# A change to a kernel

A Trainium2 kernel in raw Bass. Each change is traced through the code before it is run; then its result is given, and at the end why.

## The inputs

From the reference program:

~~~python
kernel_name = 'mk_dlrm_tower_d1_rec_r8_7b6139'
~~~

The reference program's inputs, by name, type and shape:

~~~text
dense_ctx: float32 [512, 16]
ids: int32 [512, 39]
tbl_0: float32 [12500, 16]
tbl_1: float32 [1250, 16]
tbl_2: float32 [1250, 16]
tbl_3: float32 [1250, 16]
tbl_4: float32 [1250, 16]
tbl_5: float32 [1250, 16]
tbl_6: float32 [125000, 16]
tbl_7: float32 [1000, 16]
tbl_8: float32 [1250, 16]
tbl_9: float32 [12500, 16]
tbl_10: float32 [1250, 16]
tbl_11: float32 [125000, 16]
tbl_12: float32 [1000, 16]
tbl_13: float32 [125000, 16]
tbl_14: float32 [1000, 16]
tbl_15: float32 [12500, 16]
tbl_16: float32 [12500, 16]
tbl_17: float32 [125000, 16]
tbl_18: float32 [1000, 16]
tbl_19: float32 [125000, 16]
tbl_20: float32 [1250, 16]
tbl_21: float32 [1250, 16]
tbl_22: float32 [1000, 16]
tbl_23: float32 [1000, 16]
tbl_24: float32 [125000, 16]
tbl_25: float32 [12500, 16]
tbl_26: float32 [125000, 16]
tbl_27: float32 [12500, 16]
tbl_28: float32 [1250, 16]
tbl_29: float32 [125000, 16]
tbl_30: float32 [1250, 16]
tbl_31: float32 [12500, 16]
tbl_32: float32 [125000, 16]
tbl_33: float32 [1250, 16]
tbl_34: float32 [125000, 16]
tbl_35: float32 [125000, 16]
tbl_36: float32 [1250, 16]
tbl_37: float32 [1000, 16]
tbl_38: float32 [125000, 16]
W_top1: float32 [400, 512]
b_top1: float32 [512]
W_top2: float32 [512, 256]
b_top2: float32 [256]
W_top3: float32 [256, 1]
L0_rec_W0: float32 [128, 1521]
L0_rec_b0: float32 [128]
L0_rec_W1: float32 [128, 4992]
L0_rec_b1: float32 [128]
L0_rec_W2: float32 [128, 4992]
L0_rec_b2: float32 [128]
~~~

## The kernel

This version passes the check below.

~~~python
from contextlib import ExitStack
import concourse.bass as bass
from concourse import mybir
F32 = mybir.dt.float32
F32R = mybir.dt.float32r
I32 = mybir.dt.int32
U32 = mybir.dt.uint32
ALU = mybir.AluOpType
ACT = mybir.ActivationFunctionType
AX = mybir.AxisListType
P = 128
B, NF, D, H = 512, 39, 16, 128
CH = B // P
SPC = 4
STEPS = CH * SPC
N = B * D // STEPS
BS = N // D
JL, KL = 8, 16
NJ = 5
ND = (NF + 1) // 2
DPT = P // NF
NT0 = -(-ND // DPT)
NK1 = H // KL
ROWS_X0 = NF + ND - 1
JLAST = NF - (NJ - 1) * JL
GB = P // D
GRP = N // P
NG = NF + 1
L0_UNITS = [(t, min(2, NT0 - t)) for t in range(0, NT0, 2)]
def l0_rows(t):
    return NF * min(DPT, ND - DPT * t)
A_UNITS = [(J, K) for K in (0, 2) for J in range(NJ)]
B_UNITS = [(J, K) for K in (4, 6) for J in range(NJ)]
UNITS = ([("A", u) for u in A_UNITS] + [("B", u) for u in B_UNITS])
L0_FIRST = 7
for n_, u_ in enumerate(L0_UNITS):
    UNITS.insert(L0_FIRST + 2 * n_, ("L0", u_))
NU = len(UNITS)
L0_ALL = [i for i, (kind, _) in enumerate(UNITS) if kind == "L0"]
L0_LAST = L0_ALL[-1]
A_LAST = max(i for i, (kind, _) in enumerate(UNITS) if kind == "A")
B_FIRST = min(i for i, (kind, _) in enumerate(UNITS) if kind == "B")
SPLIT_MORE = [i for i in range(0, NU, 2) if i not in L0_ALL] + [21]
SPLIT_LESS = [i for i in SPLIT_MORE if i not in (16, 21)]
def is_split(i, q):
    return i in (SPLIT_MORE if q % SPC < 2 else SPLIT_LESS)
def units_before(q, split):
    return sum(is_split(i, step) == split for step in range(q) for i in range(NU))
SPLIT_PER_CHUNK = units_before(SPC, True)
WHOLE_PER_CHUNK = units_before(SPC, False)
RING_W = 4
RING_F = 2
RING_S = 3
assert SPLIT_PER_CHUNK % RING_S == 0 and SPLIT_PER_CHUNK % RING_F == 0 and WHOLE_PER_CHUNK % RING_W == 0
class Step:
    def __init__(self, c, q, has_next=True):
        self.c, self.q, self.has_next = c, q, has_next
        self.static = isinstance(c, int)
    def count(self, per_step, const):
        return self.c * (SPC * per_step) + (per_step * self.q + const)
    def units(self):
        if self.q == -1:
            return L0_ALL
        rest = [i for i in range(NU) if i not in L0_ALL]
        if not self.has_next:
            return rest
        if self.static and self.c * SPC + self.q == 0:
            return L0_ALL + rest
        return list(range(NU))
    def place(self, i, split, through=0):
        order = self.units()
        upto = order if i is None else order[:order.index(i) + through]
        before = sum(is_split(u, self.q) == split for u in upto)
        if self.q == -1:
            return before, before
        per = SPLIT_PER_CHUNK if split else WHOLE_PER_CHUNK
        const = before + units_before(self.q, split) + sum(is_split(u, -1) == split for u in L0_ALL)
        return self.c * per + const, const
    def done(self, i, split):
        return self.place(i, split, 1)[0]
def wait(eng, sem, value):
    if isinstance(value, int) and value <= 0:
        return
    eng.wait_ge(sem, value)
def build(nc, dense_ctx, ids, tables, w_top1, b_top1, w_top2, b_top2, w_top3, w0, b0, w1, b1, w2, b2,
          ident_in, mask_in, out):
    ctx = ExitStack()
    with ctx:
        def sb(name, shape, dt=F32):
            return ctx.enter_context(nc.sbuf_tensor(name, shape, dt))
        def ps(name):
            return ctx.enter_context(nc.psum_tensor(name, [P, 512], F32))
        def sem(name):
            return ctx.enter_context(nc.semaphore(name))
        x0_dram = nc.dram_tensor("x0_scratch", [ROWS_X0, B * D], F32).ap()
        x1_dram = nc.dram_tensor("x1_scratch", [STEPS, H, N], F32).ap()
        l1_split, l1_whole = ([(u[0], u[1] + m) for i, (kind, u) in enumerate(UNITS) if kind != "L0"
                               and split in (is_split(i, 0), is_split(i, 2)) for m in range(2)]
                              for split in (True, False))
        l1_split.sort(key=lambda t: t[0] == NJ - 1)
        l1_whole.sort(key=lambda t: t[0] == NJ - 1)
        w1_head = sb("w1_head", [P, len(l1_split), H], F32R)
        w1_tail = sb("w1_tail", [P, len(l1_split), H], F32R)
        w1_whole = sb("w1_whole", [P, len(l1_whole), H])
        w0_tiles = sb("w0_tiles", [P, NT0, H])
        w2_tiles = sb("w2_tiles", [P, NF, H])
        ident = sb("ident", [P, P])
        mask = sb("mask", [P, GB])
        bias = sb("bias", [P, 3])
        bias16 = sb("bias16", [P, 1])
        bias_top = sb("bias_top", [P, 6])
        wt3 = sb("wt3", [P, 2])
        g_sum = sb("g_sum", [P, NG, P])
        raw = g_sum[:, 0:NF, :].rearrange("p a b -> p (a b)")
        rep_j = sb("rep_j", [P, 2, NJ, N])
        rep_l0 = sb("rep_l0", [P, 1 + NT0, N])
        rep_x1 = sb("rep_x1", [P, NK1, N])
        z_whole = sb("z_whole", [P, RING_W, 2, N])
        z_bytes = z_whole[:].rearrange("p r t n -> p (r t n)")
        w0_raw = z_bytes[:, 0:NF * NF]
        w0_sym = z_bytes[:, 2048:2048 + ND * NF].rearrange("p (d j) -> p d j", d=ND)
        z_full = sb("z_full", [P, RING_F, 2, N])
        z_head = sb("z_head", [P, RING_S, 2, N], F32R)
        z_tail = sb("z_tail", [P, RING_S, 2, N], F32R)
        idx = sb("idx", [P, NF], I32)
        emb = sb("emb", [P, NF, D])
        x0_sb = sb("x0_sb", [P, P * D])
        x0_p = sb("x0_p", [P, CH * GRP, NF])
        x0_blk = sb("x0_blk", [P, GRP, NG, GB])
        x1_sb = sb("x1_sb", [P, N])
        x2_sb = sb("x2_sb", [P, N])
        x2_p = sb("x2_p", [P, GRP, H])
        z0 = sb("z0", [P, B])
        z1 = sb("z1", [P, B])
        wt1 = rep_j[:, 0, 0:4, :]
        wt2 = rep_l0[:].rearrange("p a n -> p (a n)")[:, 0:4 * 256].rearrange("p (t m) -> p t m", t=4)
        dense = rep_l0[:, 2, 0:CH * 16].rearrange("p (c f) -> p c f", c=CH)
        dense_t = rep_l0[0:16, 3]
        h1 = rep_x1[:, 0:4, :]
        h2 = rep_x1[:, 4:6, :]
        z2 = rep_x1[:, 6, :]
        y_sb = x1_sb[0:1, :]
        acc1 = [ps("acc1_even"), ps("acc1_odd")]
        acc0 = ps("acc0")
        turn_x2_ps = ps("turn_x2")
        turn_x0 = ps("turn_x0")
        g_ps = [ps("g_even"), ps("g_odd")]
        z2_ps = ps("z2_ps")
        h1_ps = [acc1[0], acc0, turn_x0, acc1[1]]
        ld_const, ld_w0, ld_w1, ld_w2, ld_top = sem("ld_const"), sem("ld_w0"), sem("ld_w1"), sem("ld_w2"), sem("ld_top")
        ld_dense = sem("ld_dense")
        ld_idx, gathered = sem("ld_idx"), sem("gathered")
        x0_stored, x1_stored = sem("x0_stored"), sem("x1_stored")
        first_stored, ld_first = sem("first_stored"), sem("ld_first")
        ld_rep_j = [sem("ld_rep_j_even"), sem("ld_rep_j_odd")]
        ld_rep_l0, ld_x1_a, ld_x1_b = sem("ld_rep_l0"), sem("ld_x1_a"), sem("ld_x1_b")
        out_stored = sem("out_stored")
        sp_passed, pe_passed, pool_passed = sem("sp_passed"), sem("pe_passed"), sem("pool_passed")
        w0_staged, w_turned, w_copied, w_tailed = (sem("w0_staged"), sem("w_turned"),
                                                              sem("w_copied"), sem("w_tailed"))
        b2_scaled = sem("b2_scaled")
        whole_ready, whole_used = sem("whole_ready"), sem("whole_used")
        full_ready, head_ready, tail_ready, split_used = (sem("full_ready"), sem("head_ready"), sem("tail_ready"),
                                                          sem("split_used"))
        x1_made, x2_made, z0_made = sem("x1_made"), sem("x2_made"), sem("z0_made")
        emb_turned, x0_made, x0_zeroed, x0_turned, x0p_made = (sem("emb_turned"), sem("x0_made"), sem("x0_zeroed"),
                                                               sem("x0_turned"), sem("x0p_made"))
        blk_ones, blk_made, x2_turned, x2p_made = sem("blk_ones"), sem("blk_made"), sem("x2_turned"), sem("x2p_made")
        g_summed, g_made, z1_made, z2_summed, z2_made = (sem("g_summed"), sem("g_made"), sem("z1_made"),
                                                         sem("z2_summed"), sem("z2_made"))
        dense_turned, dense_made = sem("dense_turned"), sem("dense_made")
        h1_summed, h1_made, h2_summed, h2_made, y_summed, y_made = (
            sem("h1_summed"), sem("h1_made"), sem("h2_summed"), sem("h2_made"), sem("y_summed"), sem("y_made"))
        w1_view = raw.rearrange("h (j k) -> h j k", j=NF).rearrange("h j (l g) -> h j l g", g=NK1)
        turns = []
        def w1_source(J, K):
            return w1_view[:, J * JL:min(J * JL + JL, NF), :, K]
        for a, b_ in ((0, 4), (4, NT0 - 1), (NT0 - 1, NT0)):
            srcs = [w0_sym[:, DPT * t:min(DPT * t + DPT, ND), :].rearrange("p d j -> p (d j)") for t in range(a, b_)]
            turns.append((srcs, l0_rows(a), "w0", a))
        for kind, tiles in (("split", l1_split), ("whole", l1_whole)):
            a = 0
            while a < len(tiles):
                rows = JLAST * KL if tiles[a][0] == NJ - 1 else P
                b_ = a
                while b_ < len(tiles) and b_ - a < 4 and (tiles[b_][0] == NJ - 1) == (rows < P):
                    b_ += 1
                turns.append(([w1_source(*t) for t in tiles[a:b_]], rows, kind, a))
                a = b_
        last_w1_turn = len(turns)
        for a in range(0, NF, 4):
            js = list(range(a, min(a + 4, NF)))
            turns.append(([raw[:, j * H:(j + 1) * H] for j in js], P, "w2", a))
        turn_bank = [turn_x2_ps, g_ps[0], g_ps[1], z2_ps]
        first_bank = [turn_x2_ps, g_ps[0], g_ps[1], turn_x0]
        splits_upto = [sum(t[2] == "split" for t in turns[:g + 1]) for g in range(len(turns))]
        def turn_dst(kind, rows, a, n):
            dst = {"w0": w0_tiles, "split": w1_head, "whole": w1_whole, "w2": w2_tiles}[kind]
            return dst[0:rows, a:a + n, :]
        PE_TURN_X2, PE_G = 5, (9, 11, 13, 15)
        PE_EMB = (3, 8, 13, 18)
        PE_X0P = {3: (7, 12, 17), 4: (7,)}
        PE_DENSE = 10
        PE_Z2 = 19
        Z2_PER_UNIT = 3
        PE_Z2_END = PE_Z2 + -(-NF // Z2_PER_UNIT) - NU
        TAIL_LAG = 2
        DVE_LAG = 5
        LAG = 2
        def x0p_part(q, n):
            return PE_X0P[q].index(n) + (0 if q == 3 else len(PE_X0P[3]))
        def used(eng, st, i):
            split = is_split(i, st.q)
            wait(eng, split_used if split else whole_used, st.done(i, split))
        def k_rows(J):
            return JLAST * KL if J == NJ - 1 else P
        block = ctx.enter_context(nc.Block())
        @block.sync
        def _(sp):
            def settle():
                sp.sem_inc(sp_passed, 1)
            sp.dma_start(ident[:], ident_in).then_inc(ld_const, 16)
            sp.dma_start(mask[:], mask_in).then_inc(ld_const, 16)
            for i, b_ in enumerate((b0, b1, b2)):
                sp.dma_start(bias[:, i:i + 1], b_.rearrange("(p o) -> p o", o=1)).then_inc(ld_const, 16)
            sp.dma_start(w0_raw, w0).then_inc(ld_w0, 16)
            sp.dma_start(raw, w1).then_inc(ld_w1, 16)
            def store_x0(c, cols, semaphore):
                dst = bass.ds(c * (P * D) + cols.start, cols.stop - cols.start)
                sp.dma_start(x0_dram[0:NF, dst], x0_sb[0:NF, cols]).then_inc(semaphore, 16)
                sp.dma_start(x0_dram[NF:ROWS_X0, dst], x0_sb[0:ROWS_X0 - NF, cols]).then_inc(semaphore, 16)
            def load_rep_j(st):
                settle()
                cols = bass.ds(st.count(N, 0), N)
                for J in range(NJ):
                    src = x0_dram[J * JL:(J + 1) * JL, cols].unsqueeze(1).to_broadcast([JL, KL, N])
                    sp.dma_start(rep_j[:, st.q % 2, J], src).then_inc(ld_rep_j[st.q % 2], 16)
            def load_rep_l0(st, tiles, semaphore):
                settle()
                for t in tiles:
                    first = DPT * max(t - 1, 0)
                    n = min(DPT, ND - first)
                    rows = x0_dram[first:first + NF, bass.ds(st.count(N, 0), N)]
                    src = bass.AP(tensor=rows.tensor, offset=rows.offset, dep_tracking_offset=rows.dep_tracking_offset,
                                  ap=[[B * D if t > 0 else 0, n], [B * D, NF], [1, N]])
                    sp.dma_start(rep_l0[0:n * NF, t], src).then_inc(semaphore, 16)
            def mults_done(st, i):
                settle()
                wait(sp, whole_ready, st.done(i, False))
                settle()
                wait(sp, full_ready, st.done(i, True))
                settle()
            def load_x1(st, half, semaphore):
                settle()
                src = x1_dram[bass.ds(st.count(1, 0), 1)].rearrange("s (l g) n -> (s l) g n", g=NK1)
                src = src[:, half * 4:half * 4 + 4, :].rearrange("l g n -> l (g n)").unsqueeze(0).to_broadcast([JL, KL, 4 * N])
                sp.dma_start(rep_x1[:, half * 4:half * 4 + 4, :], src).then_inc(semaphore, 16)
            def store_x1(st):
                wait(sp, x1_made, st.count(1, 1))
                settle()
                dst = x1_dram[bass.ds(st.count(1, 0), 1)].rearrange("s k n -> (s k) n")
                sp.dma_start(dst, x1_sb[:]).then_inc(x1_stored, 16)
                wait(sp, x1_stored, st.count(16, 16))
                settle()
            for t in range(2):
                sp.dma_start(wt3[:, t:t + 1], w_top3[t * P:(t + 1) * P]).then_inc(ld_dense, 16)
            for t in range(6):
                b_ = b_top1[t * P:(t + 1) * P] if t < 4 else b_top2[(t - 4) * P:(t - 3) * P]
                sp.dma_start(bias_top[:, t:t + 1], b_.rearrange("(p o) -> p o", o=1)).then_inc(ld_dense, 16)
            sp.wait_ge(w_turned, last_w1_turn)
            sp.dma_start(raw, w2).then_inc(ld_w2, 16)
            sp.wait_ge(x0_made, 4)
            store_x0(0, slice(0, N), first_stored)
            sp.wait_ge(first_stored, 32)
            load_rep_l0(Step(0, 0), range(3), ld_first)
            load_rep_l0(Step(0, 0), range(3, 1 + NT0), ld_rep_l0)
            store_x0(0, slice(N, P * D), x0_stored)
            load_rep_j(Step(0, 0))
            sp.wait_ge(x0_stored, 32)
            mults_done(Step(0, -1), None)
            load_rep_l0(Step(0, 1), range(1 + NT0), ld_rep_l0)
            store_x1(Step(0, 0))
            load_x1(Step(0, 0), 0, ld_x1_a)
            load_x1(Step(0, 0), 1, ld_x1_b)
            load_rep_j(Step(0, 1))
            store_x1(Step(0, 1))
            mults_done(Step(0, 0), A_LAST)
            load_x1(Step(0, 1), 0, ld_x1_a)
            def step(c, q, has_next=True, chunk_after=False):
                st, prev, nxt = Step(c, q, has_next), Step(c, q - 1), Step(c, q + 1)
                mults_done(prev, None)
                if not has_next:
                    load_x1(st, 1, ld_x1_b)
                    sp.dma_start(wt1[:, 0:3, :], w_top1[0:3 * P].rearrange("(t p) m -> p t m", p=P)).then_inc(ld_top, 16)
                    sp.dma_start(wt1[0:16, 3, :], w_top1[3 * P:3 * P + 16]).then_inc(ld_top, 16)
                    sp.dma_start(wt2, w_top2.rearrange("(t p) m -> p t m", p=P)).then_inc(ld_top, 16)
                    sp.dma_start(dense, dense_ctx.rearrange("(c p) f -> p c f", p=P)).then_inc(ld_top, 16)
                    return
                if q == 3 and chunk_after:
                    wait(sp, x0_stored, c * 32 + 64)
                load_rep_l0(nxt, range(1 + NT0), ld_rep_l0)
                load_x1(st, 1, ld_x1_b)
                load_rep_j(nxt)
                store_x1(nxt)
                mults_done(st, A_LAST)
                load_x1(nxt, 0, ld_x1_a)
                if q == 2 and chunk_after:
                    wait(sp, x0_made, c * 4 + 8)
                    settle()
                    store_x0(c + 1, slice(0, P * D), x0_stored)
            step(0, 1)
            with sp.Fori(0, CH - 1) as c:
                for q in range(2, 6):
                    step(c, q, chunk_after=True)
            for q in range(2, 4):
                step(CH - 1, q, has_next=q < 3)
            sp.wait_ge(y_made, 1)
            sp.dma_start(out.rearrange("b o -> o b"), y_sb).then_inc(out_stored, 16)
            sp.wait_ge(out_stored, 16)
        @block.gpsimd
        def _(pool):
            nc.gpsimd.memset(x0_sb[:], 0.0).then_inc(x0_zeroed, 1)
            def gather(c):
                if not (isinstance(c, int) and c == 0):
                    pool.wait_ge(gathered, c * (16 * NF))
                pool.dma_start(idx[:], ids[bass.ds(c * P, P), :]).then_inc(ld_idx, 16)
                pool.wait_ge(ld_idx, c * 16 + 16)
                if not (isinstance(c, int) and c == 0):
                    pool.wait_ge(emb_turned, c * 4)
                pool.sem_inc(pool_passed, 1)
                for f in range(NF):
                    pool.indirect_dma_start(
                        out=emb[:, f, :], out_offset=None, in_=tables[f],
                        in_offset=bass.IndirectOffsetOnAxis(ap=idx[:, f:f + 1].bitcast(U32), axis=0)
                    ).then_inc(gathered, 16)
            gather(0)
            with pool.Fori(1, CH) as c:
                gather(c)
        @block.tensor
        def _(pe):
            turned = [0]
            def turn_weights(g):
                srcs, rows, kind, _ = turns[g]
                if g >= len(turn_bank):
                    old = g - len(turn_bank)
                    pe.wait_ge(w_copied, old + 1)
                    wait(pe, w_tailed, splits_upto[old])
                for m, src in enumerate(srcs):
                    mm = pe.transpose(turn_bank[g % len(turn_bank)][0:rows, m * P:(m + 1) * P], src, ident[:])
                mm.then_inc(w_turned, 1)
            def turn_first(part):
                for m in range(4):
                    mm = pe.transpose(first_bank[part][0:NF, m * P:(m + 1) * P], emb[:, :, 4 * part + m], ident[:])
                mm.then_inc(emb_turned, 1)
            def turn_emb(c, part):
                if part == 0:
                    pe.wait_ge(gathered, c * (16 * NF) + 16 * NF)
                    wait(pe, x0p_made, c * 4)
                wait(pe, x0_made, c * 4 + part)
                pe.sem_inc(pe_passed, 1)
                for m in range(4):
                    mm = pe.transpose(turn_x0[0:NF, m * P:(m + 1) * P], emb[:, :, 4 * part + m], ident[:])
                mm.then_inc(emb_turned, 1)
            def turn_x0p(c, part):
                if part == 0:
                    pe.wait_ge(x0_made, c * 4 + 4)
                wait(pe, x0p_made, c * 4 + part)
                for m in range(GRP):
                    g = part * GRP + m
                    mm = pe.transpose(turn_x0[:, m * P:(m + 1) * P], x0_sb[:, g * P:(g + 1) * P], ident[:])
                mm.then_inc(x0_turned, 1)
            def unit(st, i):
                kind, u = UNITS[i]
                split = is_split(i, st.q)
                count, at = st.place(i, split)
                slot = at % (RING_S if split else RING_W)
                wait(pe, tail_ready if split else whole_ready, count + 1)
                if kind == "L0":
                    tiles = [(w0_tiles[0:l0_rows(t), t], l0_rows(t), t == 0, t == NT0 - 1)
                             for t in range(u[0], u[0] + u[1])]
                    acc = acc0
                    if i == L0_FIRST:
                        wait(pe, x1_made, st.count(1, 1))
                else:
                    J, K = u
                    tiles = []
                    for m in range(2):
                        r, first = k_rows(J), i == 0 and m == 0
                        last = i == NU - 1 and m == 1
                        if split:
                            n = l1_split.index((J, K + m))
                            tiles.append(((w1_head[0:r, n], w1_tail[0:r, n]), r, first, last))
                        else:
                            tiles.append((w1_whole[0:r, l1_whole.index((J, K + m))], r, first, last))
                    acc = acc1[st.q % 2]
                    if i == 0:
                        wait(pe, x2_made, st.count(1, -1))
                for m, (w, r, first, last) in enumerate(tiles):
                    if split:
                        head, tail = z_head[0:r, slot, m], z_tail[0:r, slot, m]
                        pe.matmul(acc[:], w[0], head, start=first, stop=False)
                        pe.matmul(acc[:], w[0], tail, start=False, stop=False)
                        mm = pe.matmul(acc[:], w[1], head, start=False, stop=last)
                    else:
                        mm = pe.matmul(acc[:], w, z_whole[0:r, slot, m], start=first, stop=last)
                mm.then_inc(split_used if split else whole_used, 1)
            def turn_x2(st):
                wait(pe, x2_made, st.count(1, 1))
                wait(pe, x2p_made, st.count(1, 0))
                for g in range(GRP):
                    mm = pe.transpose(turn_x2_ps[:, g * P:(g + 1) * P], x2_sb[:, g * P:(g + 1) * P], ident[:])
                mm.then_inc(x2_turned, 1)
            def g_products(st, groups):
                if groups[0] == 0:
                    wait(pe, x2p_made, st.count(1, 1))
                    wait(pe, blk_made, st.count(1, 1))
                for g in groups:
                    if g >= 2:
                        pe.wait_ge(g_made, st.count(GRP, g - 1))
                    pe.matmul(g_ps[g % 2][:, 0:NG * GB], x2_p[:, g], x0_blk[:, g].rearrange("p j b -> p (j b)"),
                              start=True, stop=True).then_inc(g_summed, 1)
            def l2_products(c, js):
                if js[0] == 0:
                    wait(pe, g_made, c * (GRP * SPC) + GRP * SPC)
                for j in js:
                    mm = pe.matmul(z2_ps[:, bass.ds(c * P, P)], w2_tiles[:, j], g_sum[:, j, :], start=j == 0, stop=j == NF - 1)
                if js[-1] == NF - 1:
                    mm.then_inc(z2_summed, 1)
            def step(c, q, has_next=True, chunk_next=None):
                st, prev = Step(c, q, has_next), Step(c, q - 1)
                for n, i in enumerate(st.units()):
                    if not has_next and n == PE_DENSE:
                        pe.wait_ge(ld_top, 16 * 4)
                        for m in range(CH):
                            mm = pe.transpose(turn_x0[0:16, m * P:(m + 1) * P], dense[:, m], ident[:])
                        mm.then_inc(dense_turned, 1)
                    if not (st.static and c * SPC + q == 0):
                        if n == PE_TURN_X2:
                            turn_x2(prev)
                        if n in PE_G:
                            g_products(prev, (PE_G.index(n),))
                    if q == 2 and chunk_next is not None and n in PE_EMB:
                        turn_emb(chunk_next, PE_EMB.index(n))
                    if chunk_next is not None and n in PE_X0P.get(q, ()):
                        turn_x0p(chunk_next, x0p_part(q, n))
                    if q in (4, 5):
                        first = (n - PE_Z2 + (q - 4) * NU) * Z2_PER_UNIT
                        if 0 <= first < NF:
                            l2_products(c, range(first, min(first + Z2_PER_UNIT, NF)))
                    unit(st, i)
            pe.wait_ge(ld_const, 16 * 5)
            pe.wait_ge(w0_staged, 2 * ND - 1)
            for g in range(last_w1_turn):
                if turns[g][2] != "w0":
                    pe.wait_ge(ld_w1, 16)
                turn_weights(g)
            pe.wait_ge(ld_w2, 16)
            for g in range(last_w1_turn, len(turns)):
                turn_weights(g)
            pe.wait_ge(ld_dense, 16 * 8)
            pe.wait_ge(w_copied, len(turns))
            wait(pe, w_tailed, splits_upto[-1])
            pe.wait_ge(gathered, 16 * NF)
            for part in range(4):
                turn_first(part)
            first = Step(0, -1)
            for i in first.units():
                unit(first, i)
            for part in range(SPC):
                turn_x0p(0, part)
            step(0, 0)
            step(0, 1)
            with pe.Fori(0, CH - 1) as c:
                for q in range(2, 6):
                    step(c, q, chunk_next=c + 1)
            for q in range(2, 4):
                step(CH - 1, q, has_next=q < 3)
            last = Step(CH - 1, 3, False)
            def top1(m, t, **flags):
                rhs = (z0[:], z1[:], z2, dense_t)[t]
                w = wt1[0:16, 3, m * P:(m + 1) * P] if t == 3 else wt1[:, t, m * P:(m + 1) * P]
                return pe.matmul(h1_ps[m][:], w, rhs, **{"start": False, "stop": False, **flags})
            pe.wait_ge(z0_made, STEPS)
            pe.wait_ge(dense_made, 1)
            top1(0, 3, start=True)
            top1(0, 0)
            turn_x2(last)
            top1(1, 3, start=True)
            top1(1, 0)
            g_products(last, (0, 1))
            top1(2, 3, start=True)
            top1(2, 0)
            g_products(last, (2, 3))
            top1(3, 3, start=True)
            top1(3, 0)
            pe.wait_ge(z1_made, CH)
            for m in range(4):
                top1(m, 1)
            l2_products(CH - 1, range(NF))
            pe.wait_ge(z2_made, 1)
            for m in range(4):
                top1(m, 2, stop=True).then_inc(h1_summed, 1)
            for t in range(4):
                pe.wait_ge(h1_made, t + 1)
                for m in range(2):
                    mm = pe.matmul(g_ps[m][:], wt2[:, t, m * P:(m + 1) * P], h1[:, t], start=t == 0, stop=t == 3)
                    if t == 3:
                        mm.then_inc(h2_summed, 1)
            for t in range(2):
                pe.wait_ge(h2_made, t + 1)
                mm = pe.matmul(turn_x2_ps[0:1, :], wt3[:, t:t + 1], h2[:, t], start=t == 0, stop=t == 1)
            mm.then_inc(y_summed, 1)
        @block.vector
        def _(dve):
            dve.wait_ge(ld_w0, 16)
            def diagonal(start, n):
                return w0_raw[:, start:start + (NF + 1) * (n - 1) + 1:NF + 1]
            nc.vector.tensor_copy(w0_sym[:, 0, :], diagonal(0, NF)).then_inc(w0_staged, 1)
            for d in range(1, ND):
                nc.vector.tensor_tensor(w0_sym[:, d, 0:NF - d], diagonal(d, NF - d), diagonal(NF * d, NF - d),
                                        ALU.add).then_inc(w0_staged, 1)
                nc.vector.tensor_tensor(w0_sym[:, d, NF - d:NF], diagonal(NF * (NF - d), d), diagonal(NF - d, d),
                                        ALU.add).then_inc(w0_staged, 1)
            dve.wait_ge(ld_const, 16 * 5)
            nc.vector.tensor_scalar(bias16[:], bias[:, 2:3], float(D), None, ALU.mult).then_inc(b2_scaled, 1)
            for g in range(GRP):
                nc.vector.tensor_copy(x0_blk[:, g, NF, :], mask[:]).then_inc(blk_ones, 1)
            n = 0
            for g, (srcs, rows, kind, a) in enumerate(turns):
                if kind == "split":
                    dve.wait_ge(w_copied, g + 1)
                    m = len(srcs)
                    nc.vector.tensor_tensor(
                        w1_tail[0:rows, a:a + m], turn_bank[g % len(turn_bank)][0:rows, 0:m * P].rearrange(
                            "p (t h) -> p t h", t=m),
                        w1_head[0:rows, a:a + m].bitcast(F32), ALU.subtract).then_inc(w_tailed, 1)
            def operands(st, i):
                kind, u = UNITS[i]
                if kind == "L0":
                    t, n = u
                    r = l0_rows(t)
                    return rep_l0[0:r, 0:1].to_broadcast([r, n, N]), rep_l0[0:r, 1 + t:1 + t + n]
                J, K = u
                return rep_j[:, st.q % 2, J:J + 1].to_broadcast([P, 2, N]), rep_x1[:, K:K + 2]
            def tail(st, i):
                count, at = st.place(i, True)
                slot = at % RING_S
                dve.wait_ge(head_ready, count + 1)
                wait(dve, split_used, count + (1 - RING_S))
                nc.vector.tensor_tensor(z_tail[:, slot], z_full[:, at % RING_F],
                                        z_head[:, slot].bitcast(F32), ALU.subtract).then_inc(tail_ready, 1)
            def product(st, i):
                split = is_split(i, st.q)
                count, at = st.place(i, split)
                slot = at % (RING_F if split else RING_W)
                if st.q == -1 and i == L0_FIRST:
                    dve.wait_ge(ld_first, 16 * 3)
                elif st.q == -1 and UNITS[i][1] == L0_UNITS[1]:
                    dve.wait_ge(ld_rep_l0, 16 * (NT0 - 2))
                elif i == L0_FIRST:
                    dve.wait_ge(ld_rep_l0, st.count(16 * (1 + NT0), 32 * (1 + NT0) - 16 * 3))
                if i == 0:
                    dve.wait_ge(ld_rep_j[st.q % 2], st.c * (16 * NJ * SPC // 2) + 16 * NJ * (st.q // 2 + 1))
                    dve.wait_ge(ld_x1_a, st.count(16, 16))
                if i == B_FIRST:
                    dve.wait_ge(ld_x1_b, st.count(16, 16))
                in0, in1 = operands(st, i)
                rows, tiles = in0.shape[0], in0.shape[1]
                if split:
                    wait(dve, tail_ready, count + (1 - RING_F))
                    nc.vector.tensor_tensor(z_full[:, slot], in0, in1, ALU.mult).then_inc(full_ready, 1)
                else:
                    wait(dve, whole_used, count + (1 - RING_W))
                    nc.vector.tensor_tensor(z_whole[0:rows, slot, 0:tiles], in0, in1, ALU.mult).then_inc(whole_ready, 1)
            def sum_x1(st):
                dve.wait_ge(x1_made, st.count(1, 1))
                nc.vector.tensor_reduce(z0[:, bass.ds(st.count(BS, 0), BS)], x1_sb[:].rearrange("p (b d) -> p b d", d=D),
                                        AX.X, ALU.add).then_inc(z0_made, 1)
            def step(c, q, has_next=True):
                st = Step(c, q, has_next)
                late = []
                order = st.units()
                for n, i in enumerate(order):
                    if is_split(i, q) and len(late) == RING_F:
                        tail(st, late.pop(0))
                    product(st, i)
                    if late and (order.index(late[0]) <= n - TAIL_LAG):
                        tail(st, late.pop(0))
                    if is_split(i, q):
                        late.append(i)
                    if st.static and c * SPC + q == 0 and n == order.index(L0_LAST):
                        sum_x1(st)
                    if has_next and q >= 0 and n == order.index(L0_LAST) + DVE_LAG:
                        sum_x1(Step(c, q + 1))
                for i in late:
                    tail(st, i)
            dve.wait_ge(w_turned, sum(t[2] == "w0" for t in turns))
            step(0, -1)
            step(0, 0)
            step(0, 1)
            with dve.Fori(0, CH - 1) as c:
                for q in range(2, 6):
                    step(c, q)
            for q in range(2, 4):
                step(CH - 1, q, has_next=q < 3)
        @block.scalar
        def _(act):
            act.wait_ge(ld_const, 16 * 5)
            def copy_turned(g):
                srcs, rows, kind, a = turns[g]
                act.wait_ge(w_turned, g + 1)
                m = len(srcs)
                nc.scalar.activation(turn_dst(kind, rows, a, m),
                                     turn_bank[g % len(turn_bank)][0:rows, 0:m * P].rearrange("p (t h) -> p t h", t=m),
                                     ACT.Copy).then_inc(w_copied, 1)
            def copy_x0(bank, part):
                dst = x0_sb[0:NF, :].rearrange("j (b d) -> j b d", d=D)[:, :, 4 * part:4 * part + 4]
                return nc.scalar.activation(dst.rearrange("j b m -> j m b"),
                                            bank[0:NF, :].rearrange("j (m b) -> j m b", m=4), ACT.Copy)
            def copy_emb(c, part):
                if part == 0:
                    wait(act, x0_stored, c * 32)
                    wait(act, x0_turned, c * SPC)
                act.wait_ge(emb_turned, c * 4 + (part + 1))
                copy_x0(turn_x0, part).then_inc(x0_made, 1)
            def copy_x0p(c, part):
                act.wait_ge(x0_turned, c * SPC + (part + 1))
                nc.scalar.activation(x0_p[:, part * GRP:(part + 1) * GRP, :],
                                     turn_x0[:].rearrange("p (g j) -> p g j", g=GRP)[:, :, 0:NF],
                                     ACT.Copy).then_inc(x0p_made, 1)
            def make_x1(st):
                used(act, Step(st.c, st.q - 1), L0_LAST)
                wait(act, x1_stored, st.count(16, 0))
                wait(act, z0_made, st.count(1, 0))
                nc.scalar.activation(x1_sb[:], acc0[:], ACT.Identity, bias=bias[:, 0:1]).then_inc(x1_made, 1)
            def make_x2(st):
                used(act, st, NU - 1)
                wait(act, x2_turned, st.count(1, 0))
                nc.scalar.activation(x2_sb[:], acc1[st.q % 2][:], ACT.Identity, bias=bias[:, 1:2]).then_inc(x2_made, 1)
            def make_blk(st):
                wait(act, g_summed, st.count(GRP, 0))
                part = st.q % SPC
                act.wait_ge(x0p_made, st.count(1, SPC - part))
                for b_ in range(GB):
                    ins = nc.scalar.activation(x0_blk[:, :, 0:NF, b_], x0_p[:, part * GRP:(part + 1) * GRP, :], ACT.Copy,
                                               scale=mask[:, b_:b_ + 1])
                ins.then_inc(blk_made, 1)
            def make_x2p(st):
                act.wait_ge(x2_turned, st.count(1, 1))
                wait(act, g_summed, st.count(GRP, 0))
                nc.scalar.activation(x2_p[:], turn_x2_ps[:].rearrange("p (g h) -> p g h", g=GRP),
                                     ACT.Copy).then_inc(x2p_made, 1)
            def copy_g(st, groups):
                if st.q % SPC == 0 and groups[0] == 0:
                    assert PE_Z2_END <= PE_G[0]
                    wait(act, z2_summed, st.c + st.q // SPC)
                for g in groups:
                    act.wait_ge(g_summed, st.count(GRP, g + 1))
                    b_ = (st.q % SPC) * BS + g * GB
                    nc.scalar.activation(g_sum[:, :, b_:b_ + GB],
                                         g_ps[g % 2][:, 0:NG * GB].rearrange("p (j b) -> p j b", b=GB),
                                         ACT.Copy).then_inc(g_made, 1)
            def make_z1(c):
                act.wait_ge(g_made, c * (SPC * GRP) + SPC * GRP)
                nc.scalar.activation(z1[:, bass.ds(c * P, P)], g_sum[:, NF, :], ACT.Copy).then_inc(z1_made, 1)
            def head(st, i):
                count, at = st.place(i, True)
                slot = at % RING_S
                act.wait_ge(full_ready, count + 1)
                wait(act, split_used, count + (1 - RING_S))
                nc.scalar.activation(z_head[:, slot], z_full[:, at % RING_F], ACT.Copy).then_inc(head_ready, 1)
            def step(c, q, has_next=True, chunk_next=None):
                st, prev = Step(c, q, has_next), Step(c, q - 1)
                first = st.static and c * SPC + q == 0
                order = st.units()
                for n, i in enumerate(order):
                    if is_split(i, q):
                        head(st, i)
                    if not first:
                        if n == 2:
                            make_x2(prev)
                        if n == 3:
                            make_blk(prev)
                        if n == PE_TURN_X2 + LAG:
                            make_x2p(prev)
                        if n - LAG in PE_G:
                            copy_g(prev, (PE_G.index(n - LAG),))
                    if q == 2 and chunk_next is not None and n - LAG in PE_EMB:
                        copy_emb(chunk_next, PE_EMB.index(n - LAG))
                    if chunk_next is not None and n - LAG in PE_X0P.get(q, ()):
                        copy_x0p(chunk_next, x0p_part(q, n - LAG))
                    if not has_next and n == PE_DENSE + LAG:
                        act.wait_ge(dense_turned, 1)
                        nc.scalar.activation(dense_t, turn_x0[0:16, :], ACT.Copy).then_inc(dense_made, 1)
                    if has_next and n == order.index(L0_LAST) + LAG:
                        make_x1(Step(c, q + 1))
                    if q == 4 and n == PE_G[-1] + LAG + 1:
                        make_z1(c)
            for g in range(len(turns)):
                copy_turned(g)
            act.wait_ge(x0_zeroed, 1)
            for part in range(4):
                act.wait_ge(emb_turned, part + 1)
                copy_x0(first_bank[part], part).then_inc(x0_made, 1)
            make_x1(Step(0, 0))
            for part in range(SPC):
                copy_x0p(0, part)
            act.wait_ge(blk_ones, GRP)
            act.wait_ge(b2_scaled, 1)
            step(0, 0)
            step(0, 1)
            with act.Fori(0, CH - 1) as c:
                for q in range(2, 6):
                    step(c, q, chunk_next=c + 1)
            for q in range(2, 4):
                step(CH - 1, q, has_next=q < 3)
            last = Step(CH - 1, 3, False)
            make_x2(last)
            make_blk(last)
            make_x2p(last)
            copy_g(last, (0, 1))
            copy_g(last, (2, 3))
            make_z1(CH - 1)
            act.wait_ge(z2_summed, CH)
            nc.scalar.activation(z2, z2_ps[:], ACT.Identity, bias=bias16[:]).then_inc(z2_made, 1)
            for t in range(4):
                act.wait_ge(h1_summed, t + 1)
                nc.scalar.activation(h1[:, t], h1_ps[t][:], ACT.Relu, bias=bias_top[:, t:t + 1]).then_inc(h1_made, 1)
            for t in range(2):
                act.wait_ge(h2_summed, t + 1)
                nc.scalar.activation(h2[:, t], g_ps[t][:], ACT.Relu, bias=bias_top[:, 4 + t:5 + t]).then_inc(h2_made, 1)
            act.wait_ge(y_summed, 1)
            nc.scalar.activation(y_sb, turn_x2_ps[0:1, :], ACT.Copy).then_inc(y_made, 1)
def kernel(**inputs):
    import numpy as _np
    import concourse.bacc as _bacc
    from concourse import mybir as _mybir
    from concourse.bass_utils import run_bass_kernel_spmd as _run
    nc = _bacc.Bacc("TRN2", target_bir_lowering=False, num_devices=1)
    arrays = {}
    def take(name, a):
        a = _np.ascontiguousarray(a)
        arrays[f"in_{name}"] = a
        return nc.dram_tensor(f"in_{name}", a.shape, _mybir.dt.from_np(a.dtype), kind="ExternalInput").ap()
    ap = {name: take(name, a) for name, a in inputs.items()}
    ident = take("ident", _np.eye(128, dtype=_np.float32))
    mask = take("mask", _np.repeat(_np.eye(8, dtype=_np.float32), 16, axis=0))
    out = nc.dram_tensor("out", (512, 1), _mybir.dt.float32, kind="ExternalOutput").ap()
    build(nc, ap["dense_ctx"], ap["ids"], [ap[f"tbl_{f}"] for f in range(39)], ap["W_top1"], ap["b_top1"],
          ap["W_top2"], ap["b_top2"], ap["W_top3"], ap["L0_rec_W0"], ap["L0_rec_b0"], ap["L0_rec_W1"],
          ap["L0_rec_b1"], ap["L0_rec_W2"], ap["L0_rec_b2"], ident, mask, out)
    r = _run(nc, [arrays], core_ids=[0])
    return r.results[0]["out"]
~~~

## The check

Each version is built for the chip and then run in the instruction-level simulator with its race detector on. The run must end, and the outputs must be finite and agree with the reference within bounds. A version can fail by a data race, a semaphore race, a deadlock, NaN or inf, wrong values, a read of memory that it has not written, or a refusal by the build. The simulator fills memory that was never written with NaN and refuses most reads of bytes that still belong to an earlier tile.

## Change 1, to the kernel above

~~~diff
--- before.py
+++ after.py
@@ -330,8 +330,8 @@
                 pool.sem_inc(pool_passed, 1)
                 for f in range(NF):
                     pool.indirect_dma_start(
-                        out=emb[:, f, :], out_offset=None, in_=tables[f],
-                        in_offset=bass.IndirectOffsetOnAxis(ap=idx[:, f:f + 1].bitcast(U32), axis=0)
+                        out=emb[0:32, f, :], out_offset=None, in_=tables[f],
+                        in_offset=bass.IndirectOffsetOnAxis(ap=idx[0:32, f:f + 1].bitcast(U32), axis=0)
                     ).then_inc(gathered, 16)
             gather(0)
             with pool.Fori(1, CH) as c:
~~~

### Trace

1. The diff has one hunk, in `gather(c)` on the Pool queue. The indirect DMA's destination goes from `emb[:, f, :]`, shape [128, 16], to `emb[0:32, f, :]`, shape [32, 16]. Its offset operand goes from `idx[:, f:f + 1]` to `idx[0:32, f:f + 1]`. The semaphore `gathered` still takes 16 per DMA, 39 DMAs per chunk. No bank, slot or other index changes.

2. Is the new operand legal? Destination and offsets both have 32 partitions starting at partition 0, and `.bitcast(U32)` acts on a [32, 1] slice of an I32 tensor. Each destination row is 16 fp32 values, matching a table row of D = 16. The two sides agree in row count, so nothing here is a shape mismatch for the build.

3. Are the counts still met? `gathered` rises 16 × 39 = 624 per chunk. The first consumer waits `pe.wait_ge(gathered, 16 * NF)` = 624, and `turn_emb` waits `c * 624 + 624`; for c = 1 that is 1248, for c = 3 it is 2496. The Trainium skill's DMA page says an SWDGE DMA posts its full 16 whatever the transfer's shape. All waits are reached, so no hang arises from the hunk.

4. Are the index reads still ordered? `pool.dma_start(idx[:], ids[bass.ds(c * P, P), :])` still fills all 128 partitions, and `pool.wait_ge(ld_idx, c * 16 + 16)` precedes the gathers. For the next chunk `pool.wait_ge(gathered, c * 624)` precedes the overwrite of `idx`. Rewriting `emb` for c ≥ 1 waits `emb_turned >= c * 4`, after all four transposes of the prior chunk. A smaller write set under the same waits adds no conflict.

5. Who writes `emb[32:128]`? The allocation is `emb = sb("emb", [P, NF, D])`. A search for writers of `emb` finds only the gather; the Pool memset is `nc.gpsimd.memset(x0_sb[:], 0.0)`, which touches a different tensor. No alias view of `emb` is declared: `raw`, `w0_raw`, `wt1`, `dense` and the rest are cut from other buffers. So partitions 32 to 127 of `emb` are never written in any chunk.

6. Who reads those partitions? `turn_first(part)` issues `pe.transpose(first_bank[part][0:NF, m * P:(m + 1) * P], emb[:, :, 4 * part + m], ident[:])`. For part 0, m = 0 the input is `emb[:, :, 0]`, shape [128, 39], output [39, 128]. It reads all 128 partitions, 96 of them unwritten. The same holds for all 16 transposes of chunk 0, and for `turn_emb` in chunks 1 to 3.

7. Does something hide the read? The transposes are reached after `pe.wait_ge(gathered, 16 * NF)`, which passes by step 3, and the waits before it concern weights untouched by the hunk. The read is therefore reached on every schedule. Earlier work on the chip does not help: this is a separate named SBUF tensor, not a view of one already loaded. The simulator fills such bytes with NaN.

8. What form does the failure take? Two candidates: the unwritten read is refused or reported at the transpose, or NaN passes on. Following the values: a transpose is a pass through the array, and in a product with the identity each NaN partition would meet zero weights, so NaN could even spread to the good columns. ScalarE `copy_x0(first_bank[part], part)` then puts the bank into `x0_sb[0:NF]`. At the least, batch columns 32 to 127 of chunk 0 are NaN there.

9. Does NaN survive to the output? `store_x0` sends `x0_sb` to `x0_dram`, `load_rep_l0` and `load_rep_j` broadcast it, and the products `z_whole`, `z_full`, `z_head`, `z_tail` carry it into `acc0` and `acc1`. From there `x1_sb`, `z0`, `h1` and `y_sb` follow. A finite wrong value would need the NaN dropped; the final ReLU stages might or might not keep it, on which the Trainium skill does not settle the matter, but NaN stands on the way well before that.

10. Ranking G against E: the check lists a read of memory not written as its own failure, yet what is printed for plain unwritten SBUF is a NaN fill, and the explicit refusal is tied to bytes still belonging to an earlier tile. `emb` is a raw tensor with no earlier tile. The first thing observed would then be a non-finite value, met at the transpose's input or output. The root cause is nevertheless the unwritten read, so G remains a close second.

11. Weighed: no race, no count fault and no build refusal is found; a certain fault is found, 96 of 128 partitions of `emb` read without any writer from chunk 0 on. The forecast is a failure, seen as NaN on the way from the first transposes of `emb`, with a report as an unwritten read the nearest alternative.

Verdict before the run: it produces NaN or inf (chance of passing: 2 in 100).

### Result

The version produced NaN or inf.

~~~text
NonfiniteError: turn_x2 has 14976 nan elements, 75%
~~~

## Trying a fix

Step 5 found this: `emb[32:128]` has no writer. The message names `turn_x2`, the bank of `turn_first(0)`: four transposes × 39 rows × 96 unwritten columns = 14976, 75% of 39 × 512. A repair must gather all four 32-row blocks and count every DMA.

~~~diff
--- before.py
+++ after.py
@@ -323,5 +323,5 @@
             def gather(c):
                 if not (isinstance(c, int) and c == 0):
-                    pool.wait_ge(gathered, c * (16 * NF))
+                    pool.wait_ge(gathered, c * (64 * NF))
                 pool.dma_start(idx[:], ids[bass.ds(c * P, P), :]).then_inc(ld_idx, 16)
                 pool.wait_ge(ld_idx, c * 16 + 16)
@@ -330,8 +330,9 @@
                 pool.sem_inc(pool_passed, 1)
                 for f in range(NF):
-                    pool.indirect_dma_start(
-                        out=emb[0:32, f, :], out_offset=None, in_=tables[f],
-                        in_offset=bass.IndirectOffsetOnAxis(ap=idx[0:32, f:f + 1].bitcast(U32), axis=0)
-                    ).then_inc(gathered, 16)
+                    for r in range(0, P, 32):
+                        pool.indirect_dma_start(
+                            out=emb[r:r + 32, f, :], out_offset=None, in_=tables[f],
+                            in_offset=bass.IndirectOffsetOnAxis(ap=idx[r:r + 32, f:f + 1].bitcast(U32), axis=0)
+                        ).then_inc(gathered, 16)
             gather(0)
             with pool.Fori(1, CH) as c:
@@ -355,5 +356,5 @@
             def turn_emb(c, part):
                 if part == 0:
-                    pe.wait_ge(gathered, c * (16 * NF) + 16 * NF)
+                    pe.wait_ge(gathered, c * (64 * NF) + 64 * NF)
                     wait(pe, x0p_made, c * 4)
                 wait(pe, x0_made, c * 4 + part)
@@ -461,5 +462,5 @@
             pe.wait_ge(w_copied, len(turns))
             wait(pe, w_tailed, splits_upto[-1])
-            pe.wait_ge(gathered, 16 * NF)
+            pe.wait_ge(gathered, 64 * NF)
             for part in range(4):
                 turn_first(part)
~~~

The 32-row gathers now tile all 128 partitions of `emb`, so every transpose reads written rows. Each chunk adds 4 × 39 × 16 = 2496 to `gathered`, and all three waits use that total, ending at 9984. The new risks are that higher count, 156 DMAs queued per chunk, and operands that start at partitions 32, 64 and 96. None conflicts with a printed rule, so a pass is likely. Chance of passing: 90 in 100.

The patched version was refused by the build.

~~~text
AssertionError: indirect_dma_start: the index AP on idx can start at SBUF partition 32, but it must start at partition 0. The chip reads the indices correctly only from there. Put the indices in a tile or slice that starts at partition 0, such as idx[:n]. This check applies only to the index AP.
  line 750, in kernel: build(nc, ap["dense_ctx"], ap["ids"], [ap[f"tbl_{f}"] for f in range(39)], ap["W_top1"], ap["b_top1"],
  line 320, in build: @block.gpsimd
  line 337, in _: gather(0)
  line 333, in gather: pool.indirect_dma_start(
~~~

### A second try, on top of the first

The first try's cause stands untested, since nothing ran; its patch fell short. The build refuses an index AP on `idx` that can start at partition 32. `range(0, P, 32)` gives r = 0, 32, 64, 96, so `idx[r:r + 32, ...]` starts off partition 0 in three blocks of four; r = 32 is the one named. The message says that the check concerns the index AP only, so `emb[r:r + 32]` may stay. The indices of every block must start at partition 0. Loading each block of 32 rows of `ids` into `idx[0:32]` in turn does that without more SBUF. Each reload must wait until the earlier blocks' gathers have finished with `idx`: 39 × 16 = 624 on `gathered` per block, 2496 per chunk. `ld_idx` rises 16 per block, 64 per chunk.

~~~diff
--- before.py
+++ after.py
@@ -322,16 +322,15 @@
             nc.gpsimd.memset(x0_sb[:], 0.0).then_inc(x0_zeroed, 1)
             def gather(c):
-                if not (isinstance(c, int) and c == 0):
-                    pool.wait_ge(gathered, c * (64 * NF))
-                pool.dma_start(idx[:], ids[bass.ds(c * P, P), :]).then_inc(ld_idx, 16)
-                pool.wait_ge(ld_idx, c * 16 + 16)
-                if not (isinstance(c, int) and c == 0):
-                    pool.wait_ge(emb_turned, c * 4)
-                pool.sem_inc(pool_passed, 1)
-                for f in range(NF):
-                    for r in range(0, P, 32):
+                for r in range(0, P, 32):
+                    wait(pool, gathered, c * (64 * NF) + (r // 32) * (16 * NF))
+                    pool.dma_start(idx[0:32, :], ids[bass.ds(c * P + r, 32), :]).then_inc(ld_idx, 16)
+                    pool.wait_ge(ld_idx, c * 64 + (r // 2 + 16))
+                    if r == 0 and not (isinstance(c, int) and c == 0):
+                        pool.wait_ge(emb_turned, c * 4)
+                    pool.sem_inc(pool_passed, 1)
+                    for f in range(NF):
                         pool.indirect_dma_start(
                             out=emb[r:r + 32, f, :], out_offset=None, in_=tables[f],
-                            in_offset=bass.IndirectOffsetOnAxis(ap=idx[r:r + 32, f:f + 1].bitcast(U32), axis=0)
+                            in_offset=bass.IndirectOffsetOnAxis(ap=idx[0:32, f:f + 1].bitcast(U32), axis=0)
                         ).then_inc(gathered, 16)
             gather(0)
~~~

Every index AP now starts at partition 0, while the four destinations still cover `emb`. The waits on `ld_idx` are 16, 32, 48 and 64 within a chunk, and each reload of `idx` follows the full count of all earlier gathers. PE still waits for 2496 per chunk. No SBUF is added. The remaining risks are the higher final count, 9984, and the offset inside `bass.ds`; both follow forms already used, so a pass is likely. Chance of passing: 92 in 100.

The patched version passed the check.

The run confirms that four blocks of 32 rows, each with offsets at `idx[0:32]`, fill `emb`, and that the totals 64 and 2496 per chunk hold; it was not run on a chip. The patch cures the fault. It holds each block's gathers until those of the block before have finished, since one `idx` slice is reloaded three times per chunk. The first try's "A repair must gather all four 32-row blocks" is too strict: one gather of all 128 rows per table, as before the change, also writes all of `emb`. The first forecast's "None conflicts with a printed rule" did not cover the build's rule for index operands.

## Why change 1 failed

The rule that decides the case here comes from the check's description, together with the transposes that read `emb`: memory never written is filled with NaN, and these transposes passed it on into `turn_x2`. Before the change, `out=emb[:, f, :]` protected these lines, because each gather wrote all 128 partitions that a transpose takes.

The first try met a second rule, stated by the build: the index AP of an indirect DMA must start at SBUF partition 0, as the chip reads the indices correctly only from there. The destination may start elsewhere.

A chip would be harmed too by the code's own logic: 96 of every 128 batch rows would hold whatever lay in `emb` instead of their embeddings (not run).

The trace in hindsight. Steps 5 and 6 decided it. A count in step 4 is off: `emb_turned` rises once per part, and each part is four transposes, so `c * 4` covers all 16 transposes of the prior chunk, not four; the ordering it argues for holds. Step 8 left open that NaN "could even spread to the good columns"; the 75% settles this for the simulator, since 32 of 128 columns per transpose stay clean. Step 10's doubt between a refused read and a NaN is settled by the message, which reports NaN in the transposes' output bank. Step 9's doubt about the ReLU stages stays open, because the report concerns the first bank, long before them. Step 2 judged the offset operand by its row count and its start at partition 0; the first try showed that this start is a condition of the build, which the patched version keeps for every block.

To carry over. When a gather's destination is narrowed to fewer partitions, compare the partitions written with those each later reader takes; a completion count that does not depend on the transfer's shape will not reveal the gap. When the gather is split into partition blocks, the destination may move, but each block's indices must start at partition 0.
